# A change to a kernel

A Trainium2 kernel in raw Bass for eight cores. Each change is traced through the code before it is run; then its result is given, and at the end why.

## The inputs

From the reference program:

~~~python
kernel_name = 'mk_hybrid_d1_jaxref_r8_827d92'
~~~

The reference program's inputs, by name, type and shape, before any split over the cores:

~~~text
L0_attn_a_x: float32 [2, 1024, 128]
L0_attn_a_Wq: float32 [128, 128]
L0_attn_a_bq: float32 [128]
L0_attn_a_Wkd: float32 [128, 64]
L0_attn_a_bkd: float32 [64]
L0_attn_a_Wku: float32 [32, 256]
L0_attn_a_bku: float32 [256]
L0_attn_a_Wo: float32 [128, 128]
L0_attn_a_bo: float32 [128]
L0_attn_b_W_q: float32 [128, 128]
L0_attn_b_W_k: float32 [128, 128]
L0_attn_b_W_v: float32 [128, 128]
L0_attn_b_W_o: float32 [128, 128]
L0_attn_b_W_down_kv: float32 [128, 32]
L0_attn_b_W_up_k: float32 [32, 128]
L0_attn_b_W_up_v: float32 [32, 128]
L0_ffn_gate_w: float32 [64, 128]
L0_ffn_gate_bias: float32 [64]
L0_ffn_eg_w: float32 [64, 64, 128]
L0_ffn_eu_w: float32 [64, 64, 128]
L0_ffn_ed_w: float32 [64, 128, 64]
L0_ffn_sg_w: float32 [128, 128]
L0_ffn_su_w: float32 [128, 128]
L0_ffn_sd_w: float32 [128, 128]
~~~

## The kernel

This version passes the check below. Parts that the changes do not touch are left out, as marked.

~~~python
from collections import namedtuple
from contextlib import ExitStack
import concourse.bass as bass
from concourse import mybir
F32 = mybir.dt.float32
BF16 = mybir.dt.bfloat16
F16 = mybir.dt.float16
ALU = mybir.AluOpType
ACT = mybir.ActivationFunctionType
AX = mybir.AxisListType
U32 = mybir.dt.uint32
P = 128
B, T, C, H = 2, 1024, 128, 16
D = C // H
CORES = 8
KT = T // P
OWN = B * KT // CORES
PAIRS_OF_TILES = KT // OWN
HG = 4
NG = H // HG
BANK = 512
E, I, TOPK, GROUPS, TOPG = 64, 64, 6, 8, 4
PAIRS = E // 2
LAT = 32
# ... lines 25 to 27 left out
TERMS = 3
# ... lines 29 to 39 left out
class Phase:
    def __init__(self, nc, whole, scope, label, like=None):
        self.nc, self.whole, self.scope, self.label = nc, whole, scope, label
        self.sems, self.like = {}, like.sems if like else {}
    def sem(self, *names):
        for n in names:
            if n not in self.sems:
                self.sems[n] = self.like[n] if n in self.like else \
                    self.whole.enter_context(self.nc.semaphore(f"{n}_{self.label}"))
        made = [self.sems[n] for n in names]
        return made if len(made) > 1 else made[0]
    def sb(self, name, shape, dt):
        return self.scope.enter_context(self.nc.sbuf_tensor(f"{name}_{self.label}", shape, dt))
def clear_semaphores(sp, phases):
    numbers = sorted({s.num for ph in phases for s in ph.sems.values()})
    first = numbers[0]
    for n, after in zip(numbers, numbers[1:] + [None]):
        if after != n + 1:
            sp.sem_clear(range(first, n + 1))
            first = after
def kernel_program(nc, ins, spread, out):
    with ExitStack() as whole:
        def keep(s, shape, dt):
            return whole.enter_context(nc.sbuf_tensor(s, shape, dt))
        ps = whole.enter_context(nc.psum_tensor("ps", [P, 8 * BANK], F32))
        def bank(i, n=1):
            return ps[:, i * BANK:(i + n) * BANK]
        phases = {}
        def phase(label, scope, like=None):
            phases[label] = Phase(nc, whole, scope, label, phases.get(like))
            return phases[label]
        row = lambda a: a.rearrange("(o n) -> o n", o=1)
        first = {"ident": (ins["ident"], [P, P], F32), "factors": (ins["factors"], [P, 16], F32),
                 "wq": (ins["wq"], [P, NG, P], F32), "qk_bias": (ins["qk_bias"], [P, 4 * NG], F32),
                 "wkd": (ins["wkd"], [P, 2, LROWS], F32), "bkd": (ins["bkd"], [LROWS, 2], F32),
                 "wku": (ins["wku"], [LROWS, NG * P + C], F32),
                 "bv": (row(ins["bv"]).broadcast_to([P, C]), [P, C], F32)}
        later = {"ident_h": (ins["ident_h"], [P, P], F16),
# ... lines 78 to 87 left out
        w = {key: keep(f"w_{key}", shape, dt) for group in (first, later) for key, (_, shape, dt) in group.items()}
        x_tok = keep("x_tok", [P, KT, C], F32)
        v_group = keep("v_group", [P, KT, NG, HG, 32], F32)
        wh = keep("wh", [P, PAIRS + 1, 3 * P], F16)
        wl = keep("wl", [P, PAIRS + 1, 3 * P], F16)
        ident_loaded, first_loaded, later_loaded, second_loaded = (
            whole.enter_context(nc.semaphore(s)) for s in ("ident_loaded", "first_loaded", "later_loaded", "second_loaded"))
        attn_first = keep("attn_tok", [P, KT, NG, HG, D], F32)
        x_halves = keep("x_halves", [P, 2, T], F16)
        xh, xl = x_halves[:, 0, :], x_halves[:, 1, :]
        begun = keep("first_weight_halves", [P, KT // 2, 2, E], F16)
        begun_score = keep("first_weights", [P, KT // 2, E], F32)
        with ExitStack() as layer:
            def lb(s, shape, dt):
                return layer.enter_context(nc.sbuf_tensor(s, shape, dt))
            q_stack = lb("q_stack", [P, 2 * NG, HG, BANK], F16)
            k_stack = lb("k_stack", [P, NG, T], F16)
            with ExitStack() as scope:
                xnT = scope.enter_context(nc.sbuf_tensor("xnT_1", [P, T], F32))
                q_flat = scope.enter_context(nc.sbuf_tensor("q_flat", [P, NG, T], F16))
                with ExitStack() as norm:
                    norm_phase(nc, phase("norm1", norm), x_tok, KT, w, xnT, bank,
# ... lines 110 to 119 stand in the diff
        wu = keep("wu3", [LROWS, 2, WU2], F16)
        latent_w = keep("latent_w", [P, LROWS], F32)
        with ExitStack() as scope:
            moe_phase(nc, phase("moe1", scope), w, x_tok, KT, xh, xl, None, wh, wl, bank,
                      loads=(second_loaded, [(w[k], second[k][0]) for k in second]), made=(wu, latent_w),
                      over=[phases[n] for n in ("norm1", "project1", "attention1")], begun=(begun, begun_score, attn_first, x_own, spread))
        with ExitStack() as layer:
            def lb(s, shape, dt):
                return layer.enter_context(nc.sbuf_tensor(s, shape, dt))
            q_stack = lb("q_stack2", [P, STACKS2, PER2, OWN * P], F16)
            k_stack = lb("k_stack2", [P, STACKS2, KPOS2 * P], F16)
            attn_tok = lb("attn_tok2", [P, OWN, NG, HG, D], F32)
            xnT = attn_first[:, :, :, :, :].rearrange("p t g h d -> p (t g h d)")
            with ExitStack() as norm:
                norm_phase(nc, phase("norm3", norm, "norm1"), x_own, KT, w, xnT, bank)
            with ExitStack() as scope:
                keys = DecayedKeys(nc, w, wu, scope.enter_context(nc.sbuf_tensor("sides3", [LROWS, 2, KPOS2 * P], F16)), k_stack)
                junk = [x_halves[:, :, :].rearrange("p x t -> p (x t)").bitcast(BF16)[:, n * BANK:(n + 1) * BANK]
                        for n in range(4)]
                second_attention(nc, phase("attention2", scope, "attention1"), w, xnT, latent_w, q_stack, keys, v_group,
                                 attn_tok, bank, w["b_wu"][:, :, :].rearrange("p x n -> p (x n)")[:, 0:T], junk,
# ... lines 141 to 148 left out
            with ExitStack() as scope:
                xnT = scope.enter_context(nc.sbuf_tensor("xnT_4", [P, OWN * P], F32))
                norm_phase(nc, phase("norm4", scope), x_own, OWN, w, xnT, bank, halves=(xh, xl, score),
                           attention=(attn_tok, w["b_wo"]), over=[phases["moe1"]])
            with ExitStack() as scope:
                moe_second(nc, phase("moe2", scope, "moe1"), w, x_own, xh, xl, score, wh, wl, bank, out)
LOGITS = 6
def norm_phase(nc, ph, x, tiles, w, xnT, bank, halves=None, attention=None, start=None, over=()):
# ... lines 157 to 166 left out
    (attn_turned, attn_ready, out_ps, added, stat_ready, var_ready, preset, rstd_ready, shift_ready, turned,
     xnT_ready, high_ready, logits_ps) = ph.sem(
        "attn_turned", "attn_ready", "out_ps", "added", "stat_ready", "var_ready", "preset", "rstd_ready",
        "shift_ready", "turned", "xnT_ready", "high_ready", "logits_ps")
    xn_ready = [ph.sem(f"xn_ready{k}") for k in range(chunks)]
    by_dve = range(1 if chunks > 1 else 0, chunks)
    if start:
        x_loaded = [ph.sem(f"x_loaded{k}") for k in range(chunks)]
# ... lines 175 to 182 left out
    with nc.Block() as block:
        if over:
            @block.sync
            def _(sp):
                clear_semaphores(sp, over)
        if start:
            x_in, v_group, q_stack, ident_loaded, first_loaded, first, later_loaded, later = start
            @block.sync
            def _(sp):
                x_tiles = x_in.rearrange("(t p) c -> p t c", p=P)
                for k in range(chunks):
                    sp.dma_start(x[:, part(k), :], x_tiles[:, part(k), :]).then_inc(x_loaded[k], 16)
                for n, (dst, src) in enumerate(first):
                    sp.dma_start(dst.ap(), src).then_inc(first_loaded if n else ident_loaded, 16)
                for dst, src in later:
                    sp.dma_start(dst.ap(), src).then_inc(later_loaded, 16)
        @block.vector
        def _(dve):
            def statistics(k):
                if attention:
                    dve.wait_ge(out_ps, k + 1)
                    rows = x[:, part(k), :].rearrange("p t c -> p (t c)")
                    nc.vector.tensor_tensor(rows, rows, bank(2 + k % 2)[:, 0:width], ALU.add).then_inc(added, 1)
# ... lines 206 to 238 left out
        def _(pool):
            def clear_some(n0, n1):
                for n in range(n0, n1):
                    clear(nc, q_stack[:, n:n + 1, :, :])
# ... lines 243 to 250 left out
            if start:
                nc.gpsimd.memset(v_group[:, :, :, :, D:D + 1], 1.0)
                nc.gpsimd.memset(v_group[:, :, :, :, D + 1:], 0.0)
        @block.tensor
        def _(pe):
            if attention:
                attn_tok, wo = attention
                def turn(k):
                    for t in some(k):
                        last = nc.tensor.transpose(bank(k % 2)[:, columns(t)],
                                                   attn_tok[:, t].rearrange("p g h d -> p (g h d)"), ident[:, :])
# ... lines 262 to 272 left out
            def logits(k):
                pe.wait_ge(xnT_ready, k + 1)
                for t in some(k):
                    last = nc.tensor.matmul(bank(LOGITS + k)[:, t % per * E:(t % per + 1) * E], xnT[:, t * P:(t + 1) * P],
# ... lines 277 to 286 left out
        def _(act):
# ... lines 288 to 299 left out
            for k in range(chunks):
                act.wait_ge(turned, per * (k + 1))
                nc.scalar.activation(xnT[:, chunk(k)], bank(4 + k)[:, 0:width], ACT.Copy).then_inc(xnT_ready, 1)
                if halves:
                    nc.scalar.activation(halves[0][:, chunk(k)], bank(4 + k)[:, 0:width], ACT.Copy, scale=XS)\
                        .then_inc(high_ready, 1)
            if halves:
                for k in range(chunks):
                    act.wait_ge(logits_ps, k + 1)
                    nc.scalar.activation(halves[2][:, part(k), :].rearrange("p t e -> p (t e)"),
                                         bank(LOGITS + k)[:, 0:per * E], ACT.Sigmoid)
MQ1, MK1, MQ2, MK2, CK2, MSIDE, MLAT, MLATW, SEL, UNSEL = 0, 1, 2, 3, 4, 5, 6, 7, 8, 8 + PAIRS_OF_TILES
def clear(nc, stack):
    return nc.gpsimd.memset(stack[:, :, :, :].rearrange("p s h t -> p (s h t)").bitcast(U32), 0)
def project_first(nc, ph, w, xnT, v_group, q_flat, q_stack, k_stack, bank, first):
    chunks = T // BANK
    per = BANK // P
    gelu = ph.sb("gelu", [LROWS, 2, T], F32)
    lat = ph.sb("lat", [LROWS, T], F32)
    lat_high = ph.sb("lat_high", [LROWS, T], F16)
    lat3 = ph.sb("lat3", [LROWS, T], F16)
    wq = ph.sb("wq_scaled", [P, NG, P], F32)
    wku_high = ph.sb("wku_high", [LROWS, NG * P + C], F16)
    wku = ph.sb("wku3", [LROWS, NG * P + C], F16)
    bias = ph.sb("bias_scaled", [P, 4 * NG], F32)
# ... lines 325 to 333 stand in the diff
        return slice(k * BANK, (k + 1) * BANK)
    with nc.Block() as block:
        @block.sync
        def _(sp):
            for g in range(NG):
# ... lines 339 to 346 stand in the diff
            for k in range(chunks):
                for part in range(2):
                    nc.tensor.matmul(bank(2 * k + part)[0:LROWS, :], w["wkd"][:, part, :], xnT[:, chunk(k)],
                                     start=True, stop=True).then_inc(gelu_ps, 1)
            pe.wait_ge(scaled, 2)
            for j, (o, g, k) in enumerate(jobs):
                if j >= RING:
                    pe.wait_ge(stacked, j - RING + 1)
                if o == 0:
                    last = nc.tensor.matmul(bank(4 + j % RING), wq[:, g, :], xnT[:, chunk(k)], start=True, stop=True)
                else:
                    if g == 0 and k == 0:
                        pe.wait_ge(weight_split, 1)
                        pe.wait_ge(lat_split, chunks)
                    last = nc.tensor.matmul(bank(4 + j % RING), wku[:, g * P:(g + 1) * P], lat3[:, chunk(k)],
                                            start=True, stop=True)
                last.then_inc(qk_ps, 1)
            for k in range(chunks):
                for t in range(per * k, per * (k + 1)):
                    last = nc.tensor.matmul(bank(k)[:, t % per * P:(t % per + 1) * P], lat3[:, t * P:(t + 1) * P],
                                            wku[:, NG * P:NG * P + C], start=True, stop=True)
                last.then_inc(v_ps, 1)
        @block.scalar
        def _(act):
# ... lines 371 to 379 left out
            for j, (o, g, k) in enumerate(jobs):
# ... lines 381 to 385 left out
                if j >= RING:
                    act.wait_ge(stacked, j - RING + 1)
                nc.scalar.activation(taken[:, j % RING, :], bank(4 + j % RING), ACT.Identity,
                                     scale=factors[:, (MQ1, MK1)[o]:(MQ1, MK1)[o] + 1],
                                     bias=bias[:, (2 * o + 1) * NG + g:(2 * o + 1) * NG + g + 1])\
                    .then_inc(taken_ready, 1)
        @block.vector
        def _(dve):
# ... lines 394 to 398 left out
            nc.vector.scalar_tensor_tensor(out=wku[:, :], in0=w["wku"][:, :], scalar=LS, in1=wku_high[:, :],
                                           op0=ALU.mult, op1=ALU.subtract).then_inc(weight_split, 1)
            for j, (o, g, k) in enumerate(jobs):
                if j < chunks:
                    dve.wait_ge(gelu_ready, 2 * (j + 1))
                    nc.vector.tensor_tensor(lat[:, chunk(j)], gelu[:, 0, chunk(j)], gelu[:, 1, chunk(j)], ALU.add)\
                        .then_inc(lat_ready, 1)
                elif j < 2 * chunks:
                    i = j - chunks
                    dve.wait_ge(lat_taken, i + 1)
                    nc.vector.scalar_tensor_tensor(out=lat3[:, chunk(i)], in0=lat[:, chunk(i)], scalar=LS,
                                                   in1=lat_high[:, chunk(i)], op0=ALU.mult, op1=ALU.subtract)\
                        .then_inc(lat_split, 1)
                dve.wait_ge(taken_ready, j + 1)
                nc.vector.scalar_tensor_tensor(
                    out=stacks[o][:, g, chunk(k)], in0=bank(4 + j % RING),
                    scalar=bias[:, 2 * o * NG + g:2 * o * NG + g + 1], in1=taken[:, j % RING, :],
                    op0=ALU.add, op1=ALU.subtract).then_inc(stacked, 1)
            for k in range(chunks):
                dve.wait_ge(v_ps, k + 1)
                nc.vector.scalar_tensor_tensor(
                    out=v_group[:, per * k:per * (k + 1), :, :, 0:D].rearrange("p t g h d -> p t (g h) d"),
# ... lines 421 to 426 stand in the diff
        self.nc, self.w, self.wu, self.sides3, self.k_stack = nc, w, wu, sides3, k_stack
        self.pieces = [(k * BANK, BANK) for k in range(T // BANK)] + [(T, OWN * P)]
    def jobs(self, stacks):
        return [(s, c) for c in (0, 2, 1) for s in stacks]
    def piece(self, c):
        return slice(self.pieces[c][0], self.pieces[c][0] + self.pieces[c][1])
    def product(self, dst, s, c):
        for side in range(2):
            last = self.nc.tensor.matmul(dst, self.wu[:, side, s * P:(s + 1) * P], self.sides3[:, side, self.piece(c)],
                                         start=side == 0, stop=side == 1)
        return last
    def take(self, dst, src):
        return self.nc.scalar.activation(dst, src, ACT.Identity, scale=self.w["factors"][:, MK2:MK2 + 1],
                                         bias=self.w["factors"][:, CK2:CK2 + 1])
Back = namedtuple("Back", "pe act dve")
ALIKE = Back(0.2, 0.2, 0.2)
BACK = Back(0.02, 0.2, 0.14)
def mixed_order(todo, steps, s_banks, st_banks, probs, first_units, transfer, lead, chain, after, ahead, sum_banks=2, busy=(0.0, 0.0, 0.0), back=ALIKE):
    free, exps, values, whole = [], [], [], []
    maxima, rows, sums = {}, {}, {}
    (pe, act, dve), pool = busy, 0.0
    done = {}
# ... lines 449 to 452 left out
    while True:
# ... lines 454 to 477 left out
        if given < len(todo):
            item, (_, _, costs, needs) = todo[given][0], todo[given]
            start = max([pe, bank_free() + back.dve] + [done[one] + back.dve for one in needs])
            choices.append((start, dve - start - lead, item))
        if n < len(steps) and n - probs < len(values) and steps[n][0] in rows:
            start = max(pe, exps[-st_banks] + back.act if len(exps) >= st_banks else 0.0, rows[steps[n][0]])
# ... lines 484 to 529 left out
        elif kind == "MT":
# ... lines 531 to 533 left out
            rows[a] = dve + transfer
# ... lines 535 to 559 left out
class CausalBlocks:
    HALF = KT // 2
    def __init__(self, q_stack, k_stack):
        self.q_stack, self.k_stack = q_stack, k_stack
    def blocks(self):
        return [(half, g) for half in range(2) for g in range(NG)]
    def max_row(self, b):
        half, g = self.blocks()[b]
        return self.q_stack[ROWS1:ROWS1 + 1, 2 * g + half, :, :].rearrange("p h t -> p (h t)")
    def units(self, half):
        units = []
        for h in range(HG):
            if half:
                units += [[(h, i, 0, BANK, 0, False)] for i in range(self.HALF)]
            for some in ([3], [0, 2]):
                col, pieces = 0, []
                for i in some:
                    n = (i + 1) * P
                    pieces.append((h, i, half * BANK, n, col, True))
                    col += n
                units.append(pieces)
            if h % 2:
                units.append([(h - 1, 1, half * BANK, 2 * P, 0, True), (h, 1, half * BANK, 2 * P, 2 * P, True)])
        return units
    def steps(self, half):
        h4 = range(HG)
        first = half * self.HALF
# ... lines 587 to 593 stand in the diff
    NB = len(blocks)
    MR = HG * HALF
    scale = D ** -0.5 / QS ** 2
    S_BANKS, ST_BANKS, O_BANK = 3, 3, 6
    PROBS = 4
    JUNK = S_BANKS + ST_BANKS
    prob = ph.sb("prob", [P, PROBS, HG, BANK], F32)
    o_sum = ph.sb("o_sum", [P, 2, BANK], F32)
    half_max = ph.sb("half_max", [P, HG, HALF, 2], F32)
    row_max = ph.sb("row_max", [P, MR], F32)
    max_neg = ph.sb("max_neg", [MR, NB, P], F16)
    inverse = ph.sb("inverse", [P, NB, HALF, HG], F32)
    junk = ph.sb("junk", [P, JUNK, BANK], BF16)
    experts, wh, wl, x_tok, xh, xl, weight_halves, score = aside
    attn = attn_tok
    attnT = ph.sb("attnT", [P, BANK], F32)
    stats = ph.sb("stats", [P, HALF, 6], F32)
    mv = ph.sb("mv", [P, HALF, 2], F32)
    ve = ph.sb("ve", [P, 4, HALF], F32)
    xn = ph.sb("xn", [P, HALF, C], F32)
    xnT = ph.sb("xnT", [P, BANK], F32)
    routing = Routing(nc, ph, w, HALF)
    (biased, stat_ready, var_ready, rstd_ready, shift_ready, xn_ready, xnT_ready, high_ready, power_ready) = ph.sem(
# ... lines 617 to 622 left out
    (slot_full, slot_free, st_full, exp_done, pv_done, o_ready, max_ready, inverse_ready, preset, selected, raw_high,
     raw_times, raw_low) = ph.sem(
        "slot_full", "slot_free", "st_full", "exp_done", "pv_done", "o_ready", "max_ready", "inverse_ready", "preset",
        "selected", "raw_high", "raw_times", "raw_low")
    max_loaded = [ph.sem(f"max_loaded{b}") for b in range(NB)]
    raw_loaded = [ph.sem(f"raw_loaded{b}") for b in range(2)]
    def high_of(k):
        return wh[:, k * BATCH:(k + 1) * BATCH, :].rearrange("p e n -> p (e n)")
    steps = [(b, s, some) for b, (half, g) in enumerate(blocks) for s, some in enumerate(plan.steps(half))]
    NS = len(steps)
    at_step = {(b, s): n for n, (b, s, _) in enumerate(steps)}
    steps_of = [len(plan.steps(half)) for half, g in blocks]
# ... lines 635 to 655 left out
    for b, (half, g) in enumerate(blocks):
        units = plan.units(half)
# ... lines 658 to 662 left out
    for n, (b, s, some) in enumerate(steps):
        width = sum(q1 - q0 for _, _, q0, q1, _ in some[0])
        of_head = width * len(some) // HG
# ... lines 666 to 672 left out
    order = mixed_order(todo, timed, S_BANKS, ST_BANKS, PROBS, len(plan.units(0)), 3.2, 0.5, aside_of_tail, NG - 1, 6, back=BACK)
# ... lines 674 to 685 left out
    with nc.Block() as block:
        @block.sync
        def _(sp):
            def load(k, i):
                if k >= 2:
                    sp.wait_ge(raw_low, BATCH * (k - 2) + i + 1)
                part, pair = slice(i * 3 * P, (i + 1) * 3 * P), k * BATCH + i
                sp.dma_start(raw[:, k % 2, part], experts[:, pair * 3 * P:(pair + 1) * 3 * P]).then_inc(raw_loaded[k % 2], 16)
            for pair in range(2 * BATCH):
                load(*divmod(pair, BATCH))
            for kind, a, u, _ in order:
                if kind == "MT":
                    sp.wait_ge(slot_free, number["MT", a, 0, 0] + 1)
                    sp.dma_start(plan.max_row(a), max_neg[:, a, :]).then_inc(max_loaded[a], 16)
# ... lines 700 to 704 left out
        def _(pe):
            pe.wait_ge(*later)
            for kind, a, u, _ in order:
# ... lines 708 to 712 left out
                if kind == "TA":
                    pe.wait_ge(slot_free, number["ON", NG - 1, 0, 0] + 1)
                    for t in range(HALF):
                        last = nc.tensor.transpose(at[:, t * P:(t + 1) * P], attn[:, t].rearrange("p g h d -> p (g h d)"),
                                                   ident[:, :])
                    last.then_inc(slot_full, 1)
                elif kind == "WO":
                    pe.wait_ge(slot_free, number["TA", 0, 0, 0] + 1)
                    for t in range(HALF):
                        last = nc.tensor.matmul(at[:, t * P:(t + 1) * P], attnT[:, t * P:(t + 1) * P], w["wo"][:, :],
                                                start=True, stop=True)
                    last.then_inc(slot_full, 1)
                elif kind == "TX":
                    pe.wait_ge(xn_ready, HALF)
                    for t in range(HALF):
                        last = nc.tensor.transpose(at[:, t * P:(t + 1) * P], xn[:, t, :], ident[:, :])
                    last.then_inc(slot_full, 1)
                elif kind == "LG":
                    pe.wait_ge(xnT_ready, 1)
                    for t in range(HALF):
                        last = nc.tensor.matmul(at[:, t * E:(t + 1) * E], xnT[:, t * P:(t + 1) * P], w["gate"][:, :],
                                                start=True, stop=True)
                    last.then_inc(slot_full, 1)
                elif kind in ("RS", "NM", "SG", "RT"):
# ... lines 737 to 742 stand in the diff
                    last.then_inc(slot_full, 1)
                elif kind == "MT":
                    pe.wait_ge(max_ready, a + 1)
                    nc.tensor.transpose(at[0:MR, 0:P], row_max[:, :], ident[:, :]).then_inc(slot_full, 1)
                elif kind == "ON":
                    pe.wait_ge(o_ready, a + 1)
                    for q in range(HALF):
                        last = nc.tensor.transpose(at[:, q * P:(q + 1) * P], o_sum[:, a % 2, q * P:(q + 1) * P], ident[:, :])
                    last.then_inc(slot_full, 1)
                elif kind == "ST":
                    b, s, some = steps[a]
                    half, g = blocks[b]
                    if s == 0 and u == 0:
                        pe.wait_ge(max_loaded[b], 16)
                    t = exps_before[a] + u
                    if t >= ST_BANKS:
                        pe.wait_ge(exp_done, t - ST_BANKS + 1)
                    dst = bank(S_BANKS + t % ST_BANKS)
                    for h, j, q0, q1, col in some[u]:
                        last = nc.tensor.matmul(dst[:, col:col + q1 - q0], k_stack[:, g, j * P:(j + 1) * P],
                                                q_stack[:, 2 * g + half, h, q0:q1], start=True, stop=True)
                    last.then_inc(st_full, 1)
                else:
                    b, s, some = steps[a]
                    half, g = blocks[b]
# ... lines 768 to 774 left out
                    for part in parts:
                        for h, i, j, q0, q1, col in part:
                            last = nc.tensor.matmul(
                                bank(O_BANK + b % 2)[32 * h:32 * h + 32, q0:q1], v_group[:, j, g, h, :],
                                prob[:, a % PROBS, i, col:col + q1 - q0], start=j == 0,
                                stop=a in last_step, skip_group_check=True)
                    last.then_inc(pv_done, 1)
        @block.scalar
        def _(act):
            def copy_out(b):
                act.wait_ge(pv_done, last_step[b] + 1)
                if b >= 2:
                    act.wait_ge(slot_full, number["ON", b - 2, 0, 0] + 1)
                nc.scalar.activation(o_sum[:, b % 2, :], bank(O_BANK + b % 2), ACT.Copy).then_inc(o_ready, 1)
            def convert(k):
                act.wait_ge(raw_loaded[k % 2], 16 * BATCH * (k // 2 + 1))
                nc.scalar.activation(raw[:, k % 2, :], raw[:, k % 2, :], ACT.Copy, scale=WS).then_inc(raw_times, 1)
                act.wait_ge(raw_times, k + 1)
                nc.scalar.activation(high_of(k), raw[:, k % 2, :], ACT.Copy).then_inc(raw_high, 1)
            for k in range(BATCHES):
                if CONVERTED_AFTER[k] is None:
                    convert(k)
            for kind, n, i, _ in order:
                if kind == "ST":
# ... lines 799 to 804 stand in the diff
                    nc.scalar.activation(prob[:, n % PROBS, i, 0:width], bank(S_BANKS + t % ST_BANKS)[:, 0:width],
                                         ACT.Exp, scale=scale).then_inc(exp_done, 1)
                    if i == len(some) - 1:
                        for k in range(BATCHES):
                            if CONVERTED_AFTER[k] == n:
                                convert(k)
                elif kind == "PV" and n in last_step:
                    copy_out(steps[n][0])
                elif kind == "SG":
                    act.wait_ge(slot_free, number["LG", 0, 0, 0] + 1)
                    nc.scalar.activation(score[:, :, :], score[:, :, :], ACT.Exp).then_inc(power_ready, 1)
        @block.vector
        def _(dve):
            dve.wait_ge(*later)
            nc.vector.memset(half_max[:, :, :, :], -3e38).then_inc(preset, 1)
            dve.wait_ge(preset, 1)
            turns = 0
            def statistics(n):
                rows = x_tok[:, 0:HALF, :].rearrange("p t c -> p (t c)")
                dve.wait_ge(biased, 1)
                nc.vector.tensor_tensor(rows, rows, slot_bank(n), ALU.add).then_inc(slot_free, 1)
                dve.wait_ge(slot_free, n + 1)
# ... lines 827 to 841 left out
            def split_normed(n):
                nc.vector.tensor_copy(xnT[:, :], slot_bank(n)).then_inc(xnT_ready, 1)
# ... lines 844 to 855 left out
            for kind, b, u, _ in on_dve:
# ... lines 857 to 865 left out
                half, g = blocks[b]
# ... lines 867 to 875 left out
                elif kind == "S":
                    units = plan.units(half)
# ... lines 878 to 897 left out
                else:
                    view = at.rearrange("p (k h m) -> p k h m", k=HALF, h=HG)
# ... lines 900 to 902 left out
                    nc.vector.tensor_tensor(
                        attn[:, half * HALF:(half + 1) * HALF, g, :, :], view[:, :, :, 0:D],
                        inverse[:, b, :, :].rearrange("p k (h o) -> p k h o", o=1).broadcast_to([P, HALF, HG, D]),
# ... lines 906 to 909 left out
        def _(pool):
            def select(n):
                for tile in diagonal(n):
                    pool.wait_ge(exp_done, exps_before[n + 1])
                    nc.gpsimd.affine_select(tile, tile, pattern=[[0, HG], [1, P]], compare_op=ALU.is_ge, fill=0.0,
# ... lines 915 to 920 left out
            pool.wait_ge(*later)
# ... lines 922 to 936 left out
def second_attention(nc, ph, w, xnT, latent_w, q_stack, keys, v_group, attn_tok, bank, raw, junk, own_rows):
# ... lines 938 to 945 left out
    sides3, k_stack, wu, piece = keys.sides3, keys.k_stack, keys.wu, keys.piece
    prob = ph.sb("prob", [P, PROBS, HG, BANK], F32)
    o_sum = ph.sb("o_sum", [P, 2, own], F32)
    half_max = ph.sb("half_max", [P, HG, OWN, 2], F32)
    row_max = ph.sb("row_max", [P, HG * OWN], F32)
    max_neg = ph.sb("max_neg", [HG * OWN, NB, P], F16)
    inverse = ph.sb("inverse", [P, NB, OWN, HG], F32)
    q_flat, value, q_taken, spare = own_rows
# ... lines 954 to 960 left out
    (lat_ps, raw_ready, plain_taken, plain_split, cleared, q_taken_ready, q_stacked, placed, slot_full, slot_free, st_full,
     exp_done, pv_done, o_ready, max_ready, inverse_ready, selected, key_taken_ready) = ph.sem(
        "lat_ps", "raw_ready", "plain_taken", "plain_split", "cleared", "q_taken_ready", "q_stacked", "placed", "slot_full",
        "slot_free", "st_full", "exp_done", "pv_done", "o_ready", "max_ready", "inverse_ready", "selected", "key_taken_ready")
    side_ready, side_taken, side_split = ([ph.sem(f"{n}{c}") for c in range(len(keys.pieces))]
                                          for n in ("side_ready", "side_taken", "side_split"))
    max_loaded = [ph.sem(f"max_loaded{b}") for b in range(NB)]
    def heads(b):
        return [s * PER2 + x for s in blocks[b] for x in range(PER2)]
    def q(h):
        return q_stack[:, h // PER2, h % PER2, :]
    def k(h):
        return k_stack[:, h // PER2, :]
# ... lines 974 to 1001 left out
    def aside(n, act, dve):
# ... lines 1003 to 1008 left out
    todo = queries(blocks[0]) + [aside(0, 1.1, 3.8)] + rows_of(blocks[0], AT_FIRST) + [aside(1, 2.0, 1.2)]
    for b in range(NB):
# ... lines 1011 to 1016 left out
        for u, (y, i, part) in enumerate(some):
            needs = ()
            if y == 0 and i == 0:
                needs = tuple(one[0] for one in (rows_of(blocks[b], LATER) if part else
# ... lines 1021 to 1038 left out
    with nc.Block() as block:
        @block.sync
        def _(sp):
            sp.wait_ge(cleared, 1)
            for kind, a, _, _ in order:
                if kind == "Q" and a in [stacks[-1] for stacks in blocks]:
                    b = [stacks[-1] for stacks in blocks].index(a)
                    first = blocks[b][0]
                    sp.wait_ge(q_stacked, a + 1)
                    for x in range(PER2):
                        rows = slice(PITCH2 * x, PITCH2 * (x + 1))
                        sp.dma_start(q_stack[rows, first:a + 1, x, :], q_flat[rows, first:a + 1, :]).then_inc(placed, 16)
                elif kind == "MT":
                    sp.wait_ge(slot_free, number["MT", a, 0, 0] + 1)
                    sp.dma_start(q_stack[ROWS2:ROWS2 + 1, blocks[a][0]:blocks[a][-1] + 1, :, :]
# ... lines 1054 to 1056 left out
        def _(pe):
            def latents(c):
                nc.tensor.matmul(bank(S_BANKS + c)[0:LROWS, :], latent_w[:, :], xnT[:, c * BANK:(c + 1) * BANK], start=True,
                                 stop=True).then_inc(lat_ps, 1)
            latents(0)
            for item in order:
# ... lines 1063 to 1072 left out
                elif kind == "Q":
                    nc.tensor.matmul(at[:, 0:own], w["b_wq"][:, a, :], xnT[:, 0:own], start=True, stop=True)\
# ... lines 1075 to 1085 left out
                elif kind == "S":
                    y, i, part = units(a)[u]
                    h = heads(a)[y]
                    if u == 0:
                        pe.wait_ge(placed, 16 * PER2 * (a + 1))
                    if y == 0 and i == 0:
                        made = [("K", s, c, 0) for s in blocks[a] for c in ((1,) if part else (0, AGAIN))]
                        pe.wait_ge(slot_free, max(number[one] for one in made) + 1)
# ... lines 1094 to 1097 left out
                elif kind == "MT":
                    rows = len(heads(a)) * OWN
                    pe.wait_ge(max_ready, a + 1)
                    nc.tensor.transpose(at[0:rows, 0:P], row_max[:, 0:rows], ident[:, :]).then_inc(slot_full, 1)
                elif kind == "ON":
                    rows = len(heads(a)) * 32
                    pe.wait_ge(o_ready, a + 1)
                    for t in range(OWN):
                        last = nc.tensor.transpose(at[:, t * P:t * P + rows], o_sum[0:rows, a % 2, t * P:(t + 1) * P],
                                                   ident[0:rows, 0:rows])
# ... lines 1108 to 1121 left out
                else:
# ... lines 1123 to 1130 left out
                    for n, (j, jv, q0, q1, col, _, _) in enumerate(segments[s]):
                        for y, h in enumerate(heads(b)):
                            last = nc.tensor.matmul(
                                accumulator(b)[32 * y:32 * y + 32, q0:q1], v_group[:, jv, h // HG, h % HG, :],
# ... lines 1135 to 1138 left out
        def _(act):
# ... lines 1140 to 1145 left out
            def copy_out(b):
                rows = 32 * len(heads(b))
# ... lines 1148 to 1150 left out
                nc.scalar.activation(o_sum[0:rows, b % 2, :], accumulator(b)[0:rows, :], ACT.Copy).then_inc(o_ready, 1)
# ... lines 1152 to 1191 left out
        def _(dve):
# ... lines 1193 to 1205 left out
            for item in order:
# ... lines 1207 to 1225 left out
                elif kind == "K":
                    job, size = making.index(item), keys.pieces[u][1]
                    dve.wait_ge(key_taken_ready, job + 1)
                    nc.vector.tensor_tensor(k_stack[:, a, piece(u)], at[:, 0:size], key_taken[job % keys.TAKEN][:, 0:size],
                                            ALU.subtract).then_inc(slot_free, 1)
                elif kind == "V":
                    nc.vector.tensor_scalar(
                        v_group[:, per * a:per * (a + 1), :, :, 0:D].rearrange("p t g h d -> p t (g h) d"),
# ... lines 1234 to 1254 left out
                elif kind == "MT":
                    rows = len(heads(a)) * OWN
                    nc.vector.tensor_scalar(max_neg[0:rows, a, :], at[0:rows, 0:P], -1.0 / QS ** 2, None, ALU.mult)\
                        .then_inc(slot_free, 1)
                else:
                    count, first = len(heads(a)), heads(a)[0]
                    view = at[:, 0:own].rearrange("p (k h m) -> p k h m", k=OWN, h=HG)[:, :, 0:count, :]
# ... lines 1262 to 1264 left out
                    nc.vector.tensor_tensor(
                        attn_tok[:, :, :, :, :].rearrange("p t g h d -> p t (g h) d")[:, :, first:first + count, :],
# ... lines 1267 to 1270 left out
        def _(pool):
            clear(nc, q_stack).then_inc(cleared, 1)
            asks = 0
            for kind, n, i, _ in order:
                if kind == "Q":
                    pool.wait_ge(q_taken_ready, asks + 1)
                    nc.gpsimd.tensor_tensor(q_flat[:, n, :], value[:, asks % VALUES, :], q_taken[:, asks % VALUES, :],
# ... lines 1278 to 1295 left out
class Routing:
    SG, SE, BIG = 8 - TOPG, 8 - TOPK, 1e30
    def __init__(self, nc, ph, w, tiles):
# ... lines 1299 to 1306 left out
        self.filled, self.step, self.weights_ready = ph.sem("filled", "step", "weights_ready")
# ... lines 1308 to 1365 left out
def moe_phase(nc, ph, w, x_tok, tiles, xh, xl, score, wh, wl, bank, out=None, loads=None, made=None, over=(), begun=None):
# ... lines 1367 to 1375 left out
    if begun:
        begun_halves, begun_score, attn_tok, x_own, spread = begun
# ... lines 1378 to 1380 left out
        GROUP, GROUPS_AHEAD = 2, 4
        comb_rows = ph.sb("comb_rows", [E, tokens], F32)
        wide = ph.sb("wide", [P, GROUPS_AHEAD, GROUP, width], F32)
        rows_ps, rows_ready, rows_stored = ph.sem("rows_ps", "rows_ready", "rows_stored")
        wide_loaded = [ph.sem(f"wide_loaded{i}") for i in range(GROUPS_AHEAD)]
# ... lines 1386 to 1390 left out
        xnT = ph.sb("xnT", [P, width], F32)
        sums = [attnT, xnT]
        partial = ph.sb("partial", [P, 6, OWN * C], F32)
        (attn_turned, attn_ready, out_ps, summed, stat_ready, var_ready, preset, rstd_ready, shift_ready, xn_ready,
         xn_turned, xnT_ready, high_ready, low_ready, logits_ps, score_ready, moved) = ph.sem(
# ... lines 1396 to 1406 left out
    if loads:
        loaded, some = loads
        wu, latent_w = made
        half = WU2 // 2
        first_layer = w["wku"][:, :].bitcast(F16)
        wu_high = [first_layer[:, 0:half], first_layer[:, half:2 * half],
                   w["wq"][0:LROWS, :, :].rearrange("p g n -> p (g n)").bitcast(F16)[:, 0:half],
                   w["causal"][0:LROWS, :].bitcast(F16)[:, 0:half]]
        kv_turned = ph.sb("kv_turned", [P, C], F32)
        wu_taken, kv_w_ps, kv_w_ready, latent_w_ps = ph.sem("wu_taken", "kv_w_ps", "kv_w_ready", "latent_w_ps")
    (comb_ps, comb_ready, gate_ps, up_ps, weight_ps, silu_done, gated_done,
     hidden_done, high_done, low_done, down_done, y_ready, turned, added, stored) = ph.sem(
# ... lines 1419 to 1459 left out
    with nc.Block() as block:
        @block.sync
        def _(sp):
            if over:
                clear_semaphores(sp, over)
            if loads:
                for dst, src in some:
                    sp.dma_start(dst.ap(), src).then_inc(loaded, 16)
            if loads:
                sp.wait_ge(loaded, 16 * len(some))
            for n, members in enumerate(loads_of):
                p, k = units[members[0]]
                if n == 0 or k != units[loads_of[n - 1][0]][1]:
                    sp.wait_ge(rows_ready, k + 1)
                    sp.dma_start(spread[:, chunk(k)], comb_rows[:, chunk(k)]).then_inc(rows_stored, 16)
                    sp.wait_ge(rows_stored, 16 * (k + 1))
                if n >= GROUPS_AHEAD:
                    sp.wait_ge(hidden_done, loads_of[n - GROUPS_AHEAD][-1] + 1)
                by_side = spread[2 * p:2 * (p + GROUP), chunk(k)].rearrange("(g e) n -> e g n", e=2)
                for e in range(2):
                    rows = by_side[e:e + 1].broadcast_to([I, GROUP, width])
                    sp.dma_start(wide[e * I:(e + 1) * I, n % GROUPS_AHEAD, :, :], rows)\
                        .then_inc(wide_loaded[n % GROUPS_AHEAD], 16)
            if out is not None:
                rows = out.rearrange("(t p) c -> p t c", p=P)
                for k in range(chunks):
                    sp.wait_ge(added, k + 1)
                    sp.dma_start(rows[:, per * k:per * (k + 1), :], x_tok[:, per * k:per * (k + 1), :])\
                        .then_inc(stored, 16)
                sp.wait_ge(stored, 16 * chunks)
        @block.tensor
        def _(pe):
# ... lines 1492 to 1527 left out
            def turn_attention():
                for t in range(per):
                    last = nc.tensor.transpose(behind[:, t * P:(t + 1) * P],
                                               attn_tok[:, per + t].rearrange("p g h d -> p (g h d)"), ident[:, :])
# ... lines 1532 to 1543 left out
            def logits():
                pe.wait_ge(xnT_ready, 1)
                pe.wait_ge(low_ready, 1)
                for t in range(per):
                    last = nc.tensor.matmul(behind[:, t * E:(t + 1) * E], xnT[:, t * P:(t + 1) * P], w["gate"][:, :],
# ... lines 1549 to 1608 left out
        def _(act):
# ... lines 1610 to 1630 left out
            for u, (p, k) in enumerate(units):
# ... lines 1632 to 1638 left out
                if begun and u == TX_AT + 1:
                    act.wait_ge(xn_turned, 1)
                    nc.scalar.activation(xnT[:, :], bank(ACC + 1)[:, 0:width], ACT.Copy).then_inc(xnT_ready, 1)
# ... lines 1642 to 1667 left out
        def _(dve):
            def sum_rows():
                dve.wait_ge(out_ps, 1)
                rows = x_tok[:, per:2 * per, :].rearrange("p t c -> p (t c)")
                nc.vector.tensor_tensor(rows, rows, bank(ACC + 1)[:, 0:width], ALU.add).then_inc(summed, 1)
# ... lines 1673 to 1694 left out
            def move(to, j, factor, to_add=None):
                nonlocal moves
                moves += 1
                rows = x_tok[:, j * OWN:(j + 1) * OWN, :].rearrange("p t c -> p (t c)")
                by = w["factors"][:, factor:factor + 1]
                if to_add is None:
                    made = nc.vector.tensor_scalar(to, rows, by, None, ALU.mult)
                else:
                    made = nc.vector.scalar_tensor_tensor(out=to, in0=rows, scalar=by, in1=to_add, op0=ALU.mult, op1=ALU.add)
# ... lines 1704 to 1762 left out
            def add_sums(k):
                dve.wait_ge(turned, k + 1)
                rows = x_tok[:, per * k:per * (k + 1), :].rearrange("p t c -> p (t c)")
                nc.vector.tensor_tensor(rows, rows, turn_bank("T", k)[:, 0:width], ALU.add).then_inc(added, 1)
# ... lines 1767 to 1817 left out
def moe_second(nc, ph, w, x_own, xh, xl, score, wh, wl, bank, out):
# ... lines 1819 to 1832 left out
    (comb_ps, comb_ready, gate_ps, up_ps, weight_ps, silu_done, up_taken, early_gated, gated_done, hidden_done, high_done,
     low_done, down_done, y_ready, turned, added, stored) = ph.sem(
# ... lines 1835 to 1851 left out
    with nc.Block() as block:
        @block.sync
        def _(sp):
            sp.wait_ge(added, 1)
            sp.dma_start(out.rearrange("(t p) c -> p t c", p=P), x_own[:, 0:tiles, :]).then_inc(stored, 16)
            sp.wait_ge(stored, 16)
# ... lines 1858 to 1925 left out
        def _(dve):
# ... lines 1927 to 1949 left out
            rows = x_own[:, 0:tiles, :].rearrange("p t c -> p (t c)")
            nc.vector.tensor_tensor(rows, rows, bank(GATE)[:, 0:width], ALU.add).then_inc(added, 1)
# ... lines 1952 to 1966 left out
def kernel(**inputs):
# ... lines 1968 to 1977 left out
    def low_rows(kept, heads, pitch, copies):
        one = np.zeros((heads, pitch), np.float32)
        for r in range(copies):
            one[:, r * D:(r + 1) * D] = r % TERMS == kept
        return one.reshape(-1)
# ... lines 1983 to 1986 left out
    shared["wkd"] = np.stack([np.concatenate([wkd[:, half]] * TERMS, 1) for half in (slice(LAT), slice(LAT, None))], 1)
    shared["bkd"] = np.concatenate([bkd.reshape(2, LAT).T] * TERMS)
    shared["wq"] = in_rows(get("L0_attn_a_Wq"), HG, PITCH1, TERMS)
    shared["wku"] = np.concatenate([np.concatenate(
        [in_rows(wku[:, :C], HG, PITCH1, TERMS).reshape(LAT, -1), wku[:, C:]], 1)] * TERMS)
    shared["bv"] = bku[C:]
    def bias_rows(b, kept, top):
        rows = in_rows(b, HG, PITCH1, TERMS)
        rows.reshape(NG, HG, PITCH1)[:, :, ROWS1] = top
        low = np.where(low_rows(kept, HG, PITCH1, TERMS) > 0, rows, np.zeros_like(rows))
        return [rows, low]
# ... lines 1998 to 2002 left out
    def one_side(side):
        rows = in_rows(get("L0_attn_b_W_up_k"), PER2, PITCH2 // 2, TERMS).reshape(LAT, STACKS2, PER2, PITCH2 // 2)
        pad = np.zeros((LAT, STACKS2, PER2, PITCH2), np.float32)
        pad[..., side * TERMS * D:(side + 1) * TERMS * D] = rows[..., :TERMS * D]
# ... lines 2007 to 2027 left out
    def side_rows(before, after):
        one = np.concatenate([np.repeat(before[None], TERMS * D, 0), np.repeat(after[None], TERMS * D, 0),
                              np.zeros((PITCH2 - ROWS2, len(before)))])
        return (QS * np.concatenate([one] * PER2)).astype(np.float32)
    feeds = []
    x = get("L0_attn_a_x")
    for core in range(CORES):
# ... lines 2035 to 2042 left out
        before = np.concatenate([np.full(n, j <= own) for j in places] + [np.zeros(n)])
# ... lines 2044 to 2048 left out
        factors[:, MQ1], factors[:, MK1] = low_rows(1, HG, PITCH1, TERMS), low_rows(2, HG, PITCH1, TERMS)
# ... lines 2050 to 2059 left out
    ins = {key[3:]: nc.dram_tensor(key, a.shape, mybir.dt.from_np(a.dtype), kind="ExternalInput").ap()
           for key, a in feeds[0].items()}
    out = nc.dram_tensor("out_0", (OWN * P, C), F32, kind="ExternalOutput").ap()
    spread = nc.dram_tensor("routing_weights", (E, T), F32, kind="Internal").ap()
# ... lines 2064 to 2066 left out
~~~

## The check

Each version is built for the chip and then run in the instruction-level simulator with its race detector on. The run must end, and the outputs must be finite and agree with the reference within bounds. A version can fail by a data race, a semaphore race, a deadlock, NaN or inf, wrong values, a read of memory that it has not written, or a refusal by the build. The simulator fills memory that was never written with NaN and refuses most reads of bytes that still belong to an earlier tile.

## Change 1, to the kernel above

~~~diff
--- before.py
+++ after.py
@@ -110,10 +110,10 @@
                                start=(ins["x"], v_group, q_stack, ident_loaded, first_loaded,
                                       [(w[k], first[k][0]) for k in first], later_loaded,
                                       [(w[k], later[k][0]) for k in later]))
-                project_first(nc, phase("project1", scope), w, xnT, v_group, q_flat, q_stack, k_stack, bank,
+                placed = project_first(nc, phase("project1", scope), w, xnT, v_group, q_flat, q_stack, k_stack, bank,
                               (first_loaded, 16 * (len(first) - 1)))
             with ExitStack() as scope:
-                causal_attention(nc, phase("attention1", scope), w, q_stack, k_stack, v_group, attn_first, bank,
+                causal_attention(nc, phase("attention1", scope), w, q_stack, k_stack, v_group, attn_first, bank, placed,
                                  (later_loaded, 16 * len(later)), (ins["experts"], wh, wl, x_tok, xh, xl, begun, begun_score))
         w |= {key: keep(f"w_{key}", shape, dt) for key, (_, shape, dt) in second.items()}
         x_own = keep("x_own", [P, KT, C], F32)
@@ -325,9 +325,10 @@
     RING = 4
     taken = ph.sb("high_of_low_rows", [P, RING, BANK], F16)
     (scaled, weight_high, weight_split, gelu_ps, gelu_ready, lat_ready, lat_taken, lat_split, qk_ps, taken_ready,
-     stacked, v_ps, placed) = ph.sem(
+     stacked, v_ps) = ph.sem(
         "scaled", "weight_high", "weight_split", "gelu_ps", "gelu_ready", "lat_ready", "lat_taken", "lat_split", "qk_ps",
-        "taken_ready", "stacked", "v_ps", "placed")
+        "taken_ready", "stacked", "v_ps")
+    placed = [ph.sem(f"placed{g}") for g in range(NG)]
     jobs = [(o, g, k) for o in range(2) for g in range(NG) for k in range(chunks)]
     factors, stacks = w["factors"], (q_flat, k_stack)
     def chunk(k):
@@ -339,8 +340,7 @@
                 sp.wait_ge(stacked, (g + 1) * chunks)
                 for h in range(HG):
                     rows = slice(PITCH1 * h, PITCH1 * (h + 1))
-                    sp.dma_start(q_stack[rows, 2 * g:2 * g + 2, h, :], q_flat[rows, g, :]).then_inc(placed, 16)
-            sp.wait_ge(placed, 16 * NG * HG)
+                    sp.dma_start(q_stack[rows, 2 * g:2 * g + 2, h, :], q_flat[rows, g, :]).then_inc(placed[g], 16)
         @block.tensor
         def _(pe):
             pe.wait_ge(*first)
@@ -421,6 +421,7 @@
                     in0=bank(k).rearrange("p (t h d) -> p t h d", t=per, h=H), scalar=1.0 / LS ** 2,
                     in1=w["bv"][:, :].rearrange("p (o h d) -> p o h d", o=1, h=H).broadcast_to([P, per, H, D]),
                     op0=ALU.mult, op1=ALU.add)
+    return placed
 class DecayedKeys:
     TAKEN = 3
     def __init__(self, nc, w, wu, sides3, k_stack):
@@ -587,7 +588,7 @@
         before = [[[(h, j, 0, BANK, 0)] for h in h4] for j in range(first + 1)]
         return before + [[[(h, first + 1, P, BANK, 0), (h, first + 3, 3 * P, BANK, 3 * P)] for h in h4],
                          [[(h + x, first + 2, 2 * P, BANK, 2 * P * x) for x in range(2)] for h in h4[::2]]]
-def causal_attention(nc, ph, w, q_stack, k_stack, v_group, attn_tok, bank, later, aside):
+def causal_attention(nc, ph, w, q_stack, k_stack, v_group, attn_tok, bank, placed, later, aside):
     ident = w["ident"]
     plan = CausalBlocks(q_stack, k_stack)
     blocks, HALF = plan.blocks(), plan.HALF
@@ -737,6 +738,8 @@
                     pass
                 elif kind == "S":
                     half, g = blocks[a]
+                    if u == 0 and half == 0:
+                        pe.wait_ge(placed[g], 16 * HG)
                     for h, i, k0, width, col, _ in plan.units(half)[u]:
                         last = nc.tensor.matmul(at[:, col:col + width], q_stack[:, 2 * g + half, h, i * P:(i + 1) * P],
                                                 k_stack[:, g, k0:k0 + width], start=True, stop=True)
@@ -799,6 +802,9 @@
                     _, _, some = steps[n]
                     width = sum(q1 - q0 for _, _, q0, q1, _ in some[i])
                     t = exps_before[n] + i
+                    if n == 0 and i == 0:
+                        for one in placed:
+                            act.wait_ge(one, 16 * HG)
                     if n >= PROBS and i == 0:
                         act.wait_ge(pv_done, n - PROBS + 1)
                     act.wait_ge(st_full, t + 1)
~~~

### Trace

1. The hunks, in order.
 - Call site: `project_first` now returns `placed`, which goes to `causal_attention` between `bank` and the `later` tuple.
 - Semaphores in `project_first`: the single `placed` leaves `ph.sem(...)`; `placed = [ph.sem(f"placed{g}") for g in range(NG)]` makes four.
 - SP in `project_first`: each DMA into `q_stack` increments `placed[g]`; the final `sp.wait_ge(placed, 16 * NG * HG)` is gone.
 - `return placed` ends `project_first`.
 - `causal_attention` gains the parameter `placed`.
 - PE: `pe.wait_ge(placed[g], 16 * HG)` before unit 0 of each half-0 block.
 - ACT: four waits on `placed` before the first exponential.

2. Names and arguments. The call passes `..., attn_first, bank, placed, (later_loaded, ...), (ins["experts"], ...)`; the signature reads `attn_tok, bank, placed, later, aside`. Positions agree. The unpacking in `project_first` now has 12 names (11 up to `stacked`, then `v_ps`) and 12 strings. `return placed` sits at function level, outside the `with` block. The printed semaphore lists of `causal_attention` do not rebind `placed`. Closed.

3. Counts. NG = 16 // 4 = 4, HG = 4, chunks = 1024 // 512 = 2. SP, g = 0: wait `stacked` >= 2, then four DMAs of +16 bring `placed0` to 64. g = 2: wait >= 6, `placed2` reaches 64. g = 3: wait >= 8, `placed3` reaches 64. Every new wait asks 16 * 4 = 64, the full sum. The Trainium skill's DMA page warns that an intermediate count may be filled by another transfer's early engines; only the complete total is awaited here, so no partial count is relied on. No other printed line increments these semaphores.

4. What the removed wait protected. First, `q_stack` had to be filled before attention read it. Second, `q_flat` had to be finished with before its scope closed and its bytes were given away. Third, the semaphore had to be quiet before its clear. Each is taken below.

5. Readers of `q_stack`. PE reads it in S as `q_stack[:, 2 * g + half, h, i * P:(i + 1) * P]` and in ST as `q_stack[:, 2 * g + half, h, q0:q1]`. `blocks()` gives (0,0), (0,1), (0,2), (0,3), (1,0) ... (1,3). Block 0, unit 0 waits `placed0`; block 3 waits `placed3`; block 4 is half 1, g = 0 and has no wait of its own. Could block 4 or a later unit of block 0 run before that wait on PE? `todo` is filled by `for b, (half, g) in enumerate(blocks)`, and `mixed_order` takes `todo[given]` at a single index, so work is issued in list order. The lines that append units are left out. On the printed structure, block 0 unit 0 precedes its other units and block 4 on the same PE stream, so one wait per g suffices. The DMA for g fills `2 * g:2 * g + 2`, both halves, so `placed[g]` covers block 4 as well.
 ST at its first step waits `max_loaded[b]`, whose DMA follows the maxima of S of that block; ST is therefore behind `placed[g]` too.

6. A second writer of `q_stack`. SP's MT transfer writes `max_row(a)`, row ROWS1 of stack `2 * g + half` over every h. If ROWS1 lies within one of the head row ranges, the placing DMA writes the same bytes. Could the earlier DMA land last and wipe out the maximum? The same SP queue gives no order, as the skill's DMA page states. The chain is: PE waits `placed[g]`, does S, raises `slot_full`; DVE takes maxima and raises `max_ready`; PE does `pe.wait_ge(max_ready, a + 1)` and transposes; DVE frees the slot; SP does `sp.wait_ge(slot_free, number["MT", a, 0, 0] + 1)` before its DMA. The placing DMA has fully landed at the head of that chain. The printed ends hold; some DVE lines in the middle are left out, but they are untouched by the change. For other g the stacks are disjoint.

7. Bytes of `q_flat`. It lives in the inner `scope` after `xnT_1`: `xnT_1` is 1024 * 4 = 4096 bytes per partition, `q_flat` is 4 * 1024 * 2 = 8192. Relative to the scope's start, `q_flat` covers 4096 to 12288. That scope closes with the DMAs possibly still reading. The attention scope opens at the same level of the same stack, and its first printed buffer is `prob`, [P, 4, 4, 512] F32 = 32768 bytes. With stack allocation from the same base, `prob` covers 0 to 32768, all of `q_flat`: the second half of slot 0 (8192 bytes each) and the first half of slot 1.

8. First writer of those bytes. ACT writes `prob[:, n % PROBS, i, 0:width]` by the exponential. Steps are numbered in order, so n = 0, i = 0 is its first. Before it, `for one in placed: act.wait_ge(one, 16 * HG)` waits for all four groups. Each DMA's completion means its reads are done, so step 1's write into slot 1, later on ACT, is covered as well. Waiting for `placed[0]` alone would not have sufficed, since slot 1 overlays groups 2 and 3; the loop takes all of them.

9. Other writers at the start of attention. GpSimd's `affine_select` on `prob` waits `exp_done`, behind ACT. DVE's `memset(half_max)` writes a buffer allocated after `prob` and `o_sum`, at 36864 or above. SP's early loads go to `raw`, and ACT's early `convert` also writes `raw` and `wh`. The definition of `raw` is left out; `wh` is a long-lived `keep` buffer. A `raw` that coexists with `prob` in use cannot share its bytes if separately allocated, so it cannot reach 4096 to 12288. The remaining `ph.sb` buffers lie above `prob`. The other tenants of the old scope, such as `gelu`, `lat` and `taken`, are not read by the placing DMAs.

10. Transfers across block boundaries. Does leaving a block demand that DMAs be done? The `later` loads start in the norm block and are awaited only by `pe.wait_ge(*later)` in attention, so in-flight transfers already cross. Earlier engine work on `q_flat` is ordered by SP's own `stacked` waits: DVE's `stacked` 2(g+1) covers both chunks of g.

11. Clearing. `moe1` has `over=[phases[n] for n in ("norm1", "project1", "attention1")]`, and `clear_semaphores` collects every entry of `ph.sems`, so `placed0` to `placed3` are included. By then PE and ACT have both waited for 64 on each, so all increments precede the end of the attention block, and the waits are inside that block. The clear stands in the next block, like that for `max_loaded`, whose waiter is also PE. `attention2` borrows only from `attention1`, so its own `placed` is not confused with these.

12. Deadlock. All 16 placing DMAs are issued in `project_first` and depend only on `stacked`, which DVE raises in that block. The ACT wait stalls exponentials at most until they land; no placing DMA needs ACT's attention work. Three semaphores are added net; the total cannot be formed from the printed lines, but the growth is small.

13. Weighing. The riskiest new access is ACT's first write to `prob` over `q_flat` while a late placing DMA reads it; the four ACT waits for 64 close it. Next is PE's S read of `q_stack`, closed by `placed[g]`. The residue is the unseen `raw` allocation and unit order. The forecast is that the version passes.

Verdict before the run: it passes the check (chance of passing: 88 in 100).

### Result

The version passed the check. It also gave the right result on a Trainium2 chip.

## Why change 1 passed

A near version failed with a semaphore race:

~~~text
SemaphoreRace: PE (I-454) waits for semaphore $133 placed_project1 >= 64, which can be met by SP (I-178) (incremented it to 16), SP (I-179) (incremented it to 32), SP (I-180) (incremented it to 48), SP (I-181) (incremented it to 64) and also by SP (I-193) (incremented it to 208), SP (I-194) (incremented it to 224), SP (I-195) (incremented it to 240), SP (I-196) (incremented it to 256): on hardware the wait may pass after either.
~~~

From that version to this one:

~~~diff
--- before.py
+++ after.py
@@ -326,7 +326,8 @@
     taken = ph.sb("high_of_low_rows", [P, RING, BANK], F16)
     (scaled, weight_high, weight_split, gelu_ps, gelu_ready, lat_ready, lat_taken, lat_split, qk_ps, taken_ready,
-     stacked, v_ps, placed) = ph.sem(
+     stacked, v_ps) = ph.sem(
         "scaled", "weight_high", "weight_split", "gelu_ps", "gelu_ready", "lat_ready", "lat_taken", "lat_split", "qk_ps",
-        "taken_ready", "stacked", "v_ps", "placed")
+        "taken_ready", "stacked", "v_ps")
+    placed = [ph.sem(f"placed{g}") for g in range(NG)]
     jobs = [(o, g, k) for o in range(2) for g in range(NG) for k in range(chunks)]
     factors, stacks = w["factors"], (q_flat, k_stack)
@@ -340,5 +341,5 @@
                 for h in range(HG):
                     rows = slice(PITCH1 * h, PITCH1 * (h + 1))
-                    sp.dma_start(q_stack[rows, 2 * g:2 * g + 2, h, :], q_flat[rows, g, :]).then_inc(placed, 16)
+                    sp.dma_start(q_stack[rows, 2 * g:2 * g + 2, h, :], q_flat[rows, g, :]).then_inc(placed[g], 16)
         @block.tensor
         def _(pe):
@@ -739,5 +740,5 @@
                     half, g = blocks[a]
                     if u == 0 and half == 0:
-                        pe.wait_ge(placed, 16 * HG * (g + 1))
+                        pe.wait_ge(placed[g], 16 * HG)
                     for h, i, k0, width, col, _ in plan.units(half)[u]:
                         last = nc.tensor.matmul(at[:, col:col + width], q_stack[:, 2 * g + half, h, i * P:(i + 1) * P],
@@ -803,5 +804,6 @@
                     t = exps_before[n] + i
                     if n == 0 and i == 0:
-                        act.wait_ge(placed, 16 * NG * HG)
+                        for one in placed:
+                            act.wait_ge(one, 16 * HG)
                     if n >= PROBS and i == 0:
                         act.wait_ge(pv_done, n - PROBS + 1)
~~~

The easiest place to break is the overlap that the removed SP wait used to forbid: attention now starts while the placing DMAs may still be writing `q_stack` and reading `q_flat`. Two things keep it right. PE waits `pe.wait_ge(placed[g], 16 * HG)` before the first S unit of each half-0 block. ACT waits for all four semaphores before its first write to `prob`, whose bytes overlay `q_flat` if the scopes reuse one base.

Each wait asks 64, and only the four DMAs of that group can add to `placed[g]`, so 64 means that all four have landed.

The near version's waits stood in the same places but on one shared `placed`. Its message shows PE I-454 waiting for 64, which SP I-178 to I-181 can meet, and also I-193 to I-196, which take the count to 256. Those last four increments are the fourth group by count. The message does not say why the middle groups are not listed.

The deciding rule is in the message, and the Trainium skill's DMA page agrees: with two DMAs in flight on one semaphore, later engine completions can fill an earlier count. The original kernel also shared one `placed`, but waited only for the whole total, `16 * NG * HG` = 256, which nothing short of all 16 DMAs can reach. No chip run of the near version is shown.

The trace in hindsight. The forecast was right. Steps 3 and 8 decided it: a full 64 per group, and four ACT waits covering slots 0 and 1 of `prob`.

Step 10 is false where it says the `later` loads are "awaited only by `pe.wait_ge(*later)` in attention": `dve.wait_ge(*later)` and `pool.wait_ge(*later)` are printed too. The conclusion there does not depend on it.

Steps 5 and 9 rested on left-out lines, the unit order and the definition of `raw`. The pass is consistent with both but does not print them. Step 7's common base is an inference from the scopes.

To carry over. When a drain of several DMA groups is split into waits per group, check that each wait's count can be reached only by that group's own DMAs, or that every other increment is ordered after the wait or after the increments that it counts, and that every later write to the source's bytes is ordered after the reads of all the groups still reading there.
